# A change to a kernel

A Trainium2 kernel in raw Bass. Each change is traced through the code before it is run; then its result is given, and at the end why.

## The inputs

From the reference program:

~~~python
kernel_name = 'mk_sandwich_d1_jaxref_r4_b61a87'
_drawn_inputs = setup_inputs
def setup_inputs(seed: int=0):
    np.random.seed(seed)
    _w = jnp.asarray
    def _L0_attn_setup():
        import jax, jax.numpy as jnp
        import numpy as np
        N_IN = 256
        KSIZE = 31
        PAD_L = 30
        HEADS = 16
        key = jax.random.key(seed)
        k1, k2 = jax.random.split(key)
        B, T, C = (2, 512, N_IN)
        x = jax.random.normal(k1, (B, T, C), dtype=jnp.float32)
        w_lin = jax.random.normal(k2, (HEADS * KSIZE, C), dtype=jnp.float32) * (1.0 / np.sqrt(C))
        return {'x': x, 'w_lin': w_lin}
    _L0_attn_in = _L0_attn_setup()
    def _L0_ffn_setup():
        import jax, jax.numpy as jnp
        import numpy as np
        HIDDEN = 256
        MOE_FF = 128
        SHARED_FF = 704
        NUM_EXPERTS = 16
        TOP_K = 2
        NORM_TOPK = True
        key = jax.random.key(seed)
        ks = jax.random.split(key, 8)
        s = 0.02
        return {'layer_input': jax.random.normal(ks[0], (1, 512, HIDDEN), dtype=jnp.float32), 'gate_w': jax.random.normal(ks[1], (NUM_EXPERTS, HIDDEN), dtype=jnp.float32) * s, 'w_gate_up': jax.random.normal(ks[2], (NUM_EXPERTS, HIDDEN, 2 * MOE_FF), dtype=jnp.float32) * s, 'w_down': jax.random.normal(ks[3], (NUM_EXPERTS, MOE_FF, HIDDEN), dtype=jnp.float32) * s, 'shared_w_gate': jax.random.normal(ks[4], (SHARED_FF, HIDDEN), dtype=jnp.float32) * s, 'shared_w_up': jax.random.normal(ks[5], (SHARED_FF, HIDDEN), dtype=jnp.float32) * s, 'shared_w_down': jax.random.normal(ks[6], (HIDDEN, SHARED_FF), dtype=jnp.float32) * s, 'shared_gate_w': jax.random.normal(ks[7], (1, HIDDEN), dtype=jnp.float32) * s}
    _L0_ffn_in = _L0_ffn_setup()
    _d = {'L0_attn_x': _L0_attn_in['x'], 'L0_attn_w_lin': _L0_attn_in['w_lin'], 'L0_ffn_gate_w': _L0_ffn_in['gate_w'], 'L0_ffn_w_gate_up': _L0_ffn_in['w_gate_up'], 'L0_ffn_w_down': _L0_ffn_in['w_down'], 'L0_ffn_shared_w_gate': _L0_ffn_in['shared_w_gate'], 'L0_ffn_shared_w_up': _L0_ffn_in['shared_w_up'], 'L0_ffn_shared_w_down': _L0_ffn_in['shared_w_down'], 'L0_ffn_shared_gate_w': _L0_ffn_in['shared_gate_w']}
    _x0 = _d['L0_attn_x']
    _d['L0_attn_x'] = jax.random.normal(jax.random.fold_in(jax.random.key(seed), 1), (4, 2048, 256), dtype=_x0.dtype)
    del _x0
    return _d
def setup_inputs(seed=0):
    import zlib
    import numpy as np
    out = dict(_drawn_inputs(seed))
    spreads = {}
    factors = {}
    for name, (base, spread) in spreads.items():
        noise = np.random.default_rng([zlib.crc32(name.encode()), seed]).standard_normal(out[name].shape)
        drawn = base * np.exp(spread * noise) if base else spread * noise
        out[name] = jnp.asarray(drawn.astype(out[name].dtype))
    for name, factor in factors.items():
        out[name] = (out[name] * factor).astype(out[name].dtype)
    return out
~~~

## The kernel

This version passes the check below. Parts that the changes do not touch are left out, as marked.

~~~python
from contextlib import ExitStack
import concourse.bass as bass
from concourse import mybir
F32 = mybir.dt.float32
F32R = mybir.dt.float32r
BF16 = mybir.dt.bfloat16
U32 = mybir.dt.uint32
I32 = mybir.dt.int32
ALU = mybir.AluOpType
ACT = mybir.ActivationFunctionType
AX = mybir.AxisListType
P = 128
BATCH, SEQ, C = 4, 2048, 256
T = BATCH * SEQ
HEADS, KS, HC = 16, 31, 16
CC = C // P
J = 32
# ... lines 18 to 22 left out
MW = SLOT_C + HS
CB = 8
NCH = NB // CB
NT = T // P
FF, E, MF = 704, 16, 128
FT = 6
FL = FF - (FT - 1) * P
GW = 18
TOPK = 2
NBLK = T * TOPK // P + E - 1
SLOTS = (NBLK + 1) * P
NBK = NBLK + 1
EPS = 1e-5
def wait_apart(eng, passed, sem, value):
    eng.wait_ge(sem, value)
    eng.sem_inc(passed, 1)
def build_program(nc, x, xp, wd, gw, wsh, wdn, we, out):
    first_d = nc.dram_tensor("first_stores", [8, P, 4], F32).ap()
    xn_d = nc.dram_tensor("xn_scratch", [BATCH, NBB + 1, J, C], F32).ap()
    yn_d = nc.dram_tensor("yn_scratch", [NT, P, C], F32).ap()
    ynt_d = nc.dram_tensor("ynt_scratch", [NT, P, CC, P], F32).ap()
# ... lines 44 to 49 stand in the diff
        ident = sb("ident", [P, P])
        ones = sb("ones", [P, P])
        neg_half = sb("neg_half", [P, 4])
        eps = sb("eps", [P, 4])
        logits = sb("logits", [P, NT, GW])
        slots = sb("slots", [P, NT, TOPK], U32)
        share = sb("share", [P, NT, TOPK])
        shgate = sb("shgate", [P, NT])
        ids = sb("ids", [P, NBK], U32)
        block_expert = sb("block_expert", [1, NBK + 12], I32)
        banks = ctx.enter_context(nc.psum_tensor("bank", [P, 8, 512], F32))
        pb = [banks[:, i] for i in range(8)]
        top = TopTwo(nc, logits, sb, ctx.enter_context(nc.semaphore("top_step")))
        low = Area(ctx, nc, "low_parts", 4 * (CC * 2 * FF + FT * C))
        split = [sb("gh", [P, CC, 2 * FF], F32R), low.put("gl", [P, CC, 2 * FF], F32R, 0),
                 sb("dh", [P, FT, C], F32R), low.put("dl", [P, FT, C], F32R, 4 * CC * 2 * FF)]
        raw = low.put("graw", [P, CC, 2 * FF], F32, 0), low.put("draw", [P, FT, C], F32, 4 * CC * 2 * FF)
        sems = {n: ctx.enter_context(nc.semaphore("sh_" + n)) for n in Shared.SEMS}
        rows = Area(ctx, nc, "rows", 3 * 8192)
        turned = (rows.put("yt", [P, 2, 4, CC, P], F32, 0), rows.put("yh", [P, 2, CC, 512], F32R, 8192),
                  rows.put("yl", [P, 2, CC, 512], F32R, 16384))
        sh = Shared(nc, sems, split, turned, ynt_d, shgate, pb)
        attention(nc, x, xp, wd, gw, wsh, wdn, split, raw, rows, sems, turned, sh, xn_d, yn_d, ynt_d, x2_d, ident, ones, neg_half, eps, logits, top, banks, pb)
        work = Area(ctx, nc, "work", 3 * 8192)
        sh.work_in(work)
        yo = work.put("yo", [P, 8, C], F32, 16384)
        so = sb("so", [P, 4, C])
        s_kept = ctx.enter_context(nc.semaphore("kept"))
        x_full = ctx.enter_context(nc.semaphore("e_x_full"))
        yo_out = [ctx.enter_context(nc.semaphore(f"e_yo_out{k}")) for k in range(8)]
        xg_in = [ctx.enter_context(nc.semaphore(f"e_xg_in{k}")) for k in range(8)]
        with ExitStack() as inner:
            parts = Area(inner, nc, "expert_parts", 2 * E * 3 * C * 4)
            eh = parts.put("eh", [P, E, 3 * C], F32R, 0)
            el = parts.put("el", [P, E, 3 * C], F32R, E * 3 * C * 4)
# ... lines 85 to 91 stand in the diff
    def __init__(self, ctx, nc, name, size):
        self.nc, self.start = nc, -(-nc.sbuf_base // 32) * 32
        ctx.enter_context(nc.sbuf_tensor(name, [P, size // 4 + 8], F32))
    def put(self, name, shape, dt, at):
        return self.nc.alloc_sbuf_tensor_at(name, shape, dt, offset=self.start + at)
class TopTwo:
    EARLY = NT - 8
    def __init__(self, nc, logits, sb, s_step):
        self.nc, self.logits, self.s_step, self.steps = nc, logits, s_step, 0
        self.iota = sb("iota_i", [P, E], I32)
        self.rev = sb("rev", [P, E])
        self.best = sb("best", [P, TOPK, NT])
        self.which = sb("which", [P, TOPK, NT])
    def done(self, ve, ins):
        self.steps += 1
        ins.then_inc(self.s_step, 1)
        ve.wait_ge(self.s_step, self.steps)
# ... lines 109 to 111 left out
    def find(self, ve, lo, hi, pick, rest):
# ... lines 113 to 115 left out
        for k in range(TOPK):
# ... lines 117 to 119 left out
            self.done(ve, v.tensor_tensor(pick[:], src, self.over_experts(best, n), ALU.is_equal))
            self.done(ve, v.tensor_tensor(pick[:], pick[:], rv, ALU.mult))
            self.done(ve, v.tensor_reduce(which, pick[:], AX.X, ALU.max))
            if k == 0:
                self.done(ve, v.tensor_tensor(pick[:], rv, self.over_experts(which, n), ALU.is_equal))
                self.done(ve, v.scalar_tensor_tensor(rest[:], pick[:], -3e38, lg, ALU.mult, ALU.add))
# ... lines 126 to 140 left out
def attention(nc, x, xp, wd, gw, wsh, wdn, split, raw, rows, sems, turned, sh, xn_d, yn_d, ynt_d, x2_d, ident, ones, neg_half, eps, logits, top, banks, pb):
# ... lines 142 to 144 left out
    with ExitStack() as ctx:
        def sb(name, shape, dt=F32):
            return ctx.enter_context(nc.sbuf_tensor(name, shape, dt))
        def sem(name):
            return ctx.enter_context(nc.semaphore(name))
# ... lines 150 to 220 left out
        def _(sp):
            def load_x(n):
                sp.wait_ge(s["xn_ok"], n * 2 + 2)
                sp.dma_start(xt[:, n % 2], x_blk[n // NPR, :, bass.ds(n % NPR * 2, 2), :]).then_inc(s[f"x_in{n % 2}"], 16)
# ... lines 225 to 229 left out
            def load_xs(n):
                q = n % 2
                if n == 0:
                    wait_apart(sp, s["sp_passed"], s["padded"], 64)
                    wait_apart(sp, s["sp_passed"], s["places_ok"], PLACES)
# ... lines 235 to 243 left out
            def load_xr(n):
                sp.wait_ge(s["x2_ok"], n * 2 + 2)
                sp.dma_start(xr[:, n % 2], x_nat[bass.ds(n * 2, 2)].rearrange("t p c -> p t c")).then_inc(s[f"xr_in{n % 2}"], 16)
            def store_x2(n):
                sp.wait_ge(s["x2_ok"], n * 2 + 6)
                sp.dma_start(x2_d[bass.ds(n * 2, 2)].rearrange("t p c -> p t c"), x2[:, n % 2]).then_inc(s[f"x2_out{n % 2}"], 16)
            def store_yn(n):
                sp.wait_ge(s["yn_ok"], n * 2 + 6)
                sp.dma_start(yn_d[bass.ds(n * 2, 2)].rearrange("t p c -> p t c"), yn[:, n % 2]).then_inc(s[f"yn_out{n % 2}"], 16)
# ... lines 253 to 281 left out
        def _(po):
# ... lines 283 to 285 left out
            nc.gpsimd.memset(ident[:], 0.0).then_inc(s["consts"], 1)
            po.wait_ge(s["zeros"], 1)
            po.wait_ge(s["consts"], 3)
            nc.gpsimd.affine_select(out=ident[:], in_=ident[:], compare_op=ALU.not_equal, fill=1.0, base=0,
                                    pattern=[[-1, P]], channel_multiplier=1).then_inc(s["ident_ok"], 1)
            def places(i):
                if i == 0:
                    nc.gpsimd.memset(xbd[:, 0], 0.0).then_inc(s["places_ok"], 1)
                if i == 1:
                    nc.gpsimd.memset(xbd[:, 1], 0.0).then_inc(s["places_ok"], 1)
                if i == 2:
                    nc.gpsimd.memset(ones[:], 1.0).then_inc(s["consts"], 1)
                    nc.gpsimd.memset(mask[:], 1.0).then_inc(s["consts"], 1)
                    nc.gpsimd.iota(top.iota[:], pattern=[[-1, E]], base=E, channel_multiplier=0).then_inc(s["consts"], 1)
                    po.wait_ge(s["consts"], 6)
                    po.wait_ge(s["places_ok"], 2)
                if 3 <= i < 3 + HS:
                    k = i - 3
                    part = slice(32 * k, 32 * k + 32)
                    po.wait_ge(s["norm_ok"], i + 4)
                    nc.gpsimd.memset(xbd[part, :, :, SLOT_C + k:SLOT_C + k + 1, :], 1.0).then_inc(s["places_ok"], 1)
                    nc.gpsimd.affine_select(out=mask[part, 0], in_=mask[part, 0], compare_op=ALU.is_ge, fill=0.0, base=-2,
                                            pattern=[[-1, J]], channel_multiplier=1).then_inc(s["places_ok"], 1)
                    nc.gpsimd.affine_select(out=mask[part, 1], in_=mask[part, 1], compare_op=ALU.is_ge, fill=0.0, base=0,
                                            pattern=[[1, J]], channel_multiplier=-1).then_inc(s["places_ok"], 1)
                    po.wait_ge(s["places_ok"], 5 + 4 * k)
                    nc.gpsimd.affine_select(out=mask[part, 1], in_=mask[part, 1], compare_op=ALU.is_ge, fill=0.0, base=J - 2,
                                            pattern=[[-1, J]], channel_multiplier=1).then_inc(s["places_ok"], 1)
                    po.wait_ge(s["places_ok"], 6 + 4 * k)
            def scales(n, q, mv_, rstd_, shift_, k, lo, hi):
                w = hi - lo
                nc.gpsimd.tensor_tensor(rstd_[:, q, lo:hi], mv_[:, q, lo:hi, 1], eps[:, 0:w], ALU.add).then_inc(s[f"var{k}_ok"], 1)
                nc.gpsimd.tensor_tensor(shift_[:, q, lo:hi], zero[:, 0:w], mv_[:, q, lo:hi, 0], ALU.subtract).then_inc(s[f"var{k}_ok"], 1)
                po.wait_ge(s[f"var{k}_ok"], n * 2 + 2)
                nc.gpsimd.tensor_tensor(rstd_[:, q, lo:hi], rstd_[:, q, lo:hi], neg_half[:, 0:w], ALU.pow).then_inc(s[f"dev{k}_ok"], 1)
                po.wait_ge(s[f"dev{k}_ok"], n + 1)
                nc.gpsimd.tensor_tensor(shift_[:, q, lo:hi], shift_[:, q, lo:hi], rstd_[:, q, lo:hi], ALU.mult).then_inc(s[f"norm{k}_ok"], 1)
            def scales1(n):
                po.wait_ge(s["mv_ok"], n * 2 + 2)
                scales(n, n % 2, mv, rstd, shift, "", 0, 2)
            def scales23(h, i):
                if i < NCH:
                    po.wait_ge(s["mv2_ok"], (h * NCH + i) * 2 + 2)
                if i >= 2:
                    po.wait_ge(s["mv3_ok"], (h * NCH + i - 2) * 2 + 2)
                scales(h * (NCH + 2) + i, i % 2, mv2, rstd2, shift2, 2, 0 if i < NCH else 2, 4 if i >= 2 else 2)
            def residual(n):
                q = n % 2
                po.wait_ge(s[f"xr_in{q}"], n // 2 * 16 + 16)
                if n > 1:
                    po.wait_ge(s[f"x2_out{q}"], n // 2 * 16)
                    po.wait_ge(s["yn_ok"], n * 2 + 2)
                for t in range(2):
                    po.wait_ge(s["z_ok"], n * 2 + t + 1)
                    nc.gpsimd.tensor_tensor(x2[:, q, t], av[:, q, t], xr[:, q, t], ALU.add).then_inc(s["x2_ok"], 1)
            def taps_step(h, i):
# ... lines 342 to 344 left out
                if h == 0 and 9 <= i < 13:
                    part = slice((i - 9) % 2 * FF, (i - 9) % 2 * FF + FF)
                    po.wait_ge(s["g_hi"], i - 8)
                    nc.gpsimd.tensor_tensor(gl[:, (i - 9) // 2, part], graw[:, (i - 9) // 2, part],
                                            gh[:, (i - 9) // 2, part].bitcast(F32), ALU.subtract)
                if h == 0 and 13 <= i < 16:
                    po.wait_ge(s["g_hi"], i - 8)
# ... lines 352 to 357 left out
            po.sem_inc(s["x2_ok"], 4)
            flow(taps_step, product_step)
        @block.vector
        def _(ve):
# ... lines 362 to 388 left out
            def masked(n):
# ... lines 390 to 392 left out
                if n == 0:
                    wait_apart(ve, s["ve_passed"], s["places_ok"], PLACES)
                ve.wait_ge(s["pso_full"], n + 1)
                for g in range(NG):
                    nc.vector.tensor_tensor(
                        am[:, q, g],
                        probs[:, bass.ds(i * CB, CB), g, None, :].to_broadcast([P, CB, 2, J]),
                        mask[:, None].to_broadcast([P, CB, 2, J]), ALU.mult).then_inc(s["am_ok"], 1)
            def divided(n):
                q = n % 2
                for t in range(2):
# ... lines 404 to 409 left out
                    nc.vector.tensor_tensor(
# ... lines 411 to 413 left out
                        ALU.mult).then_inc(s["av_ok"], 1)
# ... lines 415 to 446 left out
            ve.wait_ge(s["lg_ok"], top.EARLY + 2)
# ... lines 448 to 539 left out
        def _(pe):
# ... lines 541 to 543 left out
            def turn_x(n):
                if n == NPR:
                    pe.wait_ge(s["av_ok"], (NCH - 1) * 2 + 4)
                for u in range(2):
# ... lines 548 to 550 left out
                    for c in range(CC):
                        ins = nc.tensor.transpose(psx[u][:, c * P:(c + 1) * P], xn[:, n % 2, u, c * P:(c + 1) * P], ident[:])
                    ins.then_inc(s["psx_full"], 1)
            def taps(n):
# ... lines 555 to 557 left out
                for u in range(2):
# ... lines 559 to 562 left out
                    for c in range(CC):
                        if n == 0:
                            pe.wait_ge(s["w_lo"], c + 1)
                        for a, w in ((xth, wh), (xth, wl), (xtl, wh)):
                            ins = nc.tensor.matmul(psl[q][u][:], a[:, q, u, c * P:(c + 1) * P],
# ... lines 568 to 570 left out
                    ins.then_inc(s["psl_full"], 1)
            def turn_e(n):
                for u in range(2):
                    pe.wait_ge(s["exp_ok"], n * 2 + u + 1)
                    for g in range(NG):
                        ins = nc.tensor.transpose(pse[u][:, g * P:(g + 1) * P],
                                                  ew[:, n % 2, u, g].rearrange("p k r -> p (k r)"), ident[:])
                    ins.then_inc(s["pse_full"], 1)
            def products(n, t):
# ... lines 580 to 582 left out
                for g in range(NG):
                    pe.wait_ge(s["am_ok"], n * NG + g + 1)
                    for side in range(2):
                        for b in range(CB // 2):
                            e = t * (CB // 2) + b
                            ins = nc.tensor.matmul(pso[q][t][J * b:J * b + J, g * MW:(g + 1) * MW],
                                                   am[:, q, g, e, side], xbd[:, q, e + side, :, g],
                                                   start=(g == 0 and side == 0), stop=(g == NG - 1 and side == 1),
                                                   skip_group_check=True)
                if t == 1:
                    ins.then_inc(s["pso_full"], 1)
            def turn_yn(n):
                for t in range(2):
# ... lines 596 to 598 left out
                    for c in range(CC):
                        ins = nc.tensor.transpose(psy[t][:, c * P:(c + 1) * P], yn[:, n % 2, t, c * P:(c + 1) * P], ident[:])
                    ins.then_inc(s["psy_full"], 1)
            def router(n):
# ... lines 603 to 605 left out
                for t in range(2):
                    for c in range(CC):
                        ins = nc.tensor.matmul(psy[t][:, 0:GW], ynt[:, n % 2, t, c], gws[:, c, :],
                                               start=(c == 0), stop=(c == CC - 1))
                    ins.then_inc(s["psg_full"], 1)
# ... lines 611 to 614 left out
            def product_step(h, i):
                at(h, i - 6, router)
                at(h, i, lambda n: products(n, 0))
                at(h, i - 5, turn_yn)
                at(h, i, lambda n: products(n, 1))
                if h == 1 and NCH + 2 <= i < NCH + 6:
                    part = i - NCH - 2
                    if part % 2 == 0:
                        pe.wait_ge(s["av_ok"], HALVES * NCH * 2 + part)
# ... lines 624 to 630 stand in the diff
    def __init__(self, nc, sems, split, turned, ynt_d, shgate, pb):
        self.nc, self.ynt_d, self.shgate, self.pb = nc, ynt_d, shgate, pb
        self.gh, self.gl, self.dh, self.dl = split
        self.yt, self.yh, self.yl = turned
        self.s = sems
    def work_in(self, area):
        self.sg = area.put("sg", [P, 2, 512], F32, 0)
        self.hf = area.put("hf", [P, 2, 512], F32, 4096)
        self.hh = area.put("hh", [P, 4, 512], F32R, 8192)
        self.hl = area.put("hl", [P, 4, 512], F32R, 16384)
    @staticmethod
    def size(m):
        return P if m < FT - 1 else FL
    @staticmethod
    def result(n, t):
        bank = 4 if n < FIRST else 4 + 2 * (n % 2)
# ... lines 647 to 649 left out
    def silu(self, act, n, m):
        f, k = self.size(m), m % 2
        act.wait_ge(self.s["gu_full"], n * FT + m + 1)
        self.nc.scalar.activation(self.sg[0:f, k], self.pb[2 * k][0:f, :], ACT.Silu).then_inc(self.s["sg_ok"], 1)
    def inner_high(self, act, n, m):
        f, k, g = self.size(m), m % 2, (m + FT * n) % 4
        act.wait_ge(self.s["hf_ok"], n * FT + m + 1)
        self.nc.scalar.activation(self.hh[0:f, g], self.hf[0:f, k], ACT.Copy).then_inc(self.s["hh_ok"], 1)
    def leave(self, act, n, to):
        act.wait_ge(self.s["dn_full"], n + 1)
        for t in range(4):
            o, done = to(t)
            bank, part = self.result(n, t)
            self.nc.scalar.activation(o, self.pb[bank][:, None, part], ACT.Copy,
# ... lines 664 to 666 left out
    def gated(self, ve, n, m):
        f, k = self.size(m), m % 2
        ve.wait_ge(self.s["sg_ok"], n * FT + m + 1)
        up = self.pb[2 * k + 1][:] if m < FT - 1 else self.pb[2 * k][FL:2 * FL, :]
        self.nc.vector.tensor_tensor(self.hf[0:f, k], self.sg[0:f, k], up, ALU.mult).then_inc(self.s["hf_ok"], 1)
    def inner_low(self, ve, n, m):
        f, k, g = self.size(m), m % 2, (m + FT * n) % 4
        ve.wait_ge(self.s["hh_ok"], n * FT + m + 1)
# ... lines 675 to 677 left out
    def gate_up(self, pe, n, m, halves=(0, 1)):
# ... lines 679 to 681 left out
        if n * FT + m > 1:
            pe.wait_ge(self.s["hf_ok"], n * FT + m - 1)
        for half in halves if m < FT - 1 else (0,):
            col = (2 * m + half) * P
            j = 0
            for c in range(CC):
                for w, y in ((self.gh, self.yh), (self.gh, self.yl), (self.gl, self.yh)):
                    ins = self.nc.tensor.matmul(self.pb[2 * k + half][:], w[:, c, col:col + P], y[:, n % 2, c, :],
                                                start=(j == 0), stop=(j == 5))
                    j += 1
        if 1 in halves:
            ins.then_inc(self.s["gu_full"], 1)
    def down(self, pe, n, m):
        g = (m + FT * n) % 4
        pe.wait_ge(self.s["hl_ok"], n * FT + m + 1)
        terms = ((self.hh, self.dh), (self.hh, self.dl), (self.hl, self.dh))
        if m == FT - 1:
            terms = terms[0:2]
        for t in range(4):
            bank, part = self.result(n, t)
            o = self.pb[bank][:, part]
            for j, (a, w) in enumerate(terms):
                ins = self.nc.tensor.matmul(o, a[:, g, t * P:(t + 1) * P], w[:, m, :],
                                            start=(m == 0 and t % 2 == 0 and j == 0), stop=(m == FT - 1 and j == 1),
                                            skip_group_check=True)
        if m == FT - 1:
            ins.then_inc(self.s["dn_full"], 1)
    def products(self, pe, lo, hi, between):
# ... lines 710 to 712 left out
        for n in range(lo, hi):
            for m in range(FT):
                if m + 2 < FT:
                    self.gate_up(pe, n, m + 2)
                elif n + 1 < hi:
                    self.gate_up(pe, n + 1, m + 2 - FT)
# ... lines 719 to 726 left out
                            yh[:, n % 2].bitcast(F32).rearrange("p c (t n) -> p t c n", t=4),
                            ALU.subtract).then_inc(sems["yl_ok"], 1)
def load_turned(eng, sems, yt, ynt_d, n):
    if n > 1:
        eng.wait_ge(sems["yl_ok"], n - 1)
    eng.dma_start(yt[:, n % 2], ynt_d[n * 4:n * 4 + 4].rearrange("t p c n -> p t c n")).then_inc(sems[f"yt_in{n % 2}"], 16)
# ... lines 733 to 747 stand in the diff
    with ExitStack() as ctx:
        def sb(name, shape, dt=F32):
            return ctx.enter_context(nc.sbuf_tensor(name, shape, dt))
# ... lines 751 to 761 stand in the diff
        edge = sb("edge", [P, E + 1])
        cnt = sb("cnt", [P, E])
        nblk = sb("nblk", [P, E])
        cblk = sb("cblk", [P, E])
        base = sb("base", [P, E])
        slot_f = sb("slot_f", [P, TOPK, NT])
        row_f = sb("row_f", [P, TOPK, NT])
        blk_f = sb("blk_f", [P, TOPK, NT])
# ... lines 770 to 772 left out
        def by_tile(name, at, dt=F32):
            return parts.put(name, [P, NT, E], dt, at)
        def by_expert(name, at):
            return parts.put(name, [P, E, NT], F32, at)
        hot = [by_tile(f"hot{k}", half_l + 4096 * k) for k in range(TOPK)]
        cs, ones_l, upto = by_expert("cs", half_l + 8192), by_expert("ones_l", half_l + 12288), by_expert("upto", half_l + 16384)
        pos = by_tile("pos", half_l + 20480)
        both = by_tile("both", half_h, F32R)
        at = by_tile("at", half_h + 4096)
        below = parts.put("below", [P, P], F32, half_h + 8192)
        below_r = parts.put("below_r", [P, P], F32R, half_h + 8704)
# ... lines 784 to 793 stand in the diff
            def load_expert(e):
                if e > 1:
                    sp.wait_ge(s["e_lo"], e - 1)
                sp.dma_start(eraw[:, e % 2:e % 2 + 1], we[e:e + 1].rearrange("e p w -> p e w")).then_inc(s[f"e_in{e % 2}"], 16)
            for n in range(FIRST):
                for m in range(FT):
                    k = n * FT + m
                    if m == 1:
                        load_turned(sp, sems, turned[0], ynt_d, n + 2)
                    if m == 3 and n > 0:
                        sp.wait_ge(s["so_ok"], n * 4)
                        sp.dma_start(sh_d[n * 4 - 4:n * 4].rearrange("t p c -> p t c"), so[:]).then_inc(s_kept, 16)
                    if k in LOAD_AT:
                        load_expert(LOAD_AT[k])
            sp.wait_ge(s["so_ok"], FIRST * 4)
            sp.dma_start(sh_d[FIRST * 4 - 4:FIRST * 4].rearrange("t p c -> p t c"), so[:]).then_inc(s_kept, 16)
        @block.gpsimd
        def _(po):
            nc.gpsimd.iota(blk_i[:], pattern=[[P, NBT]], base=0, channel_multiplier=1).then_inc(s["iota_ok"], 1)
            nc.gpsimd.memset(below[:], 1.0).then_inc(s["below_ok"], 1)
            nc.gpsimd.memset(ones_l[:], 1.0).then_inc(s["iota_ok"], 1)
# ... lines 815 to 832 stand in the diff
        def _(act):
            act.preload_act_table(ACT.Silu)
            nc.scalar.activation(ones_r[:], ones[:], ACT.Copy)
            act.wait_ge(s["below_ok"], 2)
            nc.scalar.activation(below_r[:], below[:], ACT.Copy).then_inc(s["below_ok"], 1)
            def exponents():
# ... lines 839 to 843 left out
            def leave(n):
                if n > 0:
                    act.wait_ge(s_kept, n * 16)
                sh.leave(act, n, lambda t: (so[:, t:t + 1], s["so_ok"]))
            for n in range(FIRST):
                for m in range(FT):
                    k = n * FT + m
# ... lines 851 to 858 left out
                    if k in COPY_AT:
                        e = COPY_AT[k]
                        act.wait_ge(s[f"e_in{e % 2}"], e // 2 * 16 + 16)
                        nc.scalar.activation(eh[:, e:e + 1], eraw[:, e % 2:e % 2 + 1], ACT.Copy).then_inc(s["e_hi"], 1)
        def leave_last(act):
            act.wait_ge(s_kept, (FIRST - 1) * 16)
            sh.leave(act, FIRST - 1, lambda t: (so[:, t:t + 1], s["so_ok"]))
        @block.vector
        def _(ve):
            v = nc.vector
            def done(ins):
                top.done(ve, ins)
# ... lines 871 to 873 left out
            def chosen():
# ... lines 875 to 877 left out
                v.tensor_tensor(both[:], hot[0][:], hot[1][:], ALU.add).then_inc(s["both_ok"], 1)
            def weights():
                ve.wait_ge(s["exp_ok"], 2)
                done(v.tensor_scalar(den[:], gap[:], -1.0, -1.0, ALU.mult, ALU.add))
                done(v.reciprocal(share[:, :, 0], den[:]))
                done(v.tensor_tensor(share[:, :, 1], gap[:], share[:, :, 0], ALU.mult))
                done(v.tensor_scalar(zs[:], zs[:], -1.0, -1.0, ALU.mult, ALU.add))
                done(v.reciprocal(shgate[:], zs[:]))
            def counts():
                half = NT // 2
                ve.wait_ge(s["sums_ok"], 2)
                ve.wait_ge(s["iota_ok"], 4)
                done(v.tensor_copy(cs[:, :, 0:half], pb[6][:].rearrange("p (t e) -> p e t", e=E)))
                v.tensor_copy(cs[:, :, half:NT], pb[7][:].rearrange("p (t e) -> p e t", e=E)).then_inc(s["cs_ok"], 1)
                ve.wait_ge(s["cs_ok"], 1)
                done(v.tensor_tensor_scan(upto[:].rearrange("p e t -> p (e t)"), ones_l[:].rearrange("p e t -> p (e t)"),
                                          cs[:].rearrange("p e t -> p (e t)"), 0.0, ALU.mult, ALU.add))
            def bases():
                done(v.memset(edge[:, 0:1], 0.0))
                done(v.tensor_copy(edge[:, 1:E + 1], upto[:, :, NT - 1]))
                done(v.tensor_tensor(cnt[:], edge[:, 1:E + 1], edge[:, 0:E], ALU.subtract))
                done(v.tensor_scalar(nblk[:], cnt[:], 1.0 / P, (P - 1.0) / (2 * P), ALU.mult, ALU.add))
                done(v.tensor_scalar(nblk[:], nblk[:], 8388608.0, 8388608.0, ALU.add, ALU.subtract))
                done(v.tensor_tensor_scan(cblk[:], ones_l[:, 0, 0:E], nblk[:], 0.0, ALU.mult, ALU.add))
                done(v.tensor_tensor(base[:], cblk[:], nblk[:], ALU.subtract))
                done(v.scalar_tensor_tensor(base[:], base[:], float(P), edge[:, 0:E], ALU.mult, ALU.subtract))
            def before():
                done(v.tensor_tensor(upto[:], upto[:], cs[:], ALU.subtract))
                done(v.tensor_tensor(upto[:], upto[:], base[:, :, None].to_broadcast([P, E, NT]), ALU.add))
            def places():
                half = NT // 2
                ve.wait_ge(s["sums_ok"], 4)
                for k in range(2):
                    done(v.tensor_tensor(pos[:, half * k:half * k + half], pb[6 + k][:].rearrange("p (t e) -> p t e", e=E),
                                         upto[:, :, half * k:half * k + half].rearrange("p e t -> p t e"), ALU.add))
            def slots_of(k):
                done(v.tensor_tensor(at[:], hot[k][:], pos[:], ALU.mult))
                done(v.tensor_reduce(slot_f[:, k], at[:], AX.X, ALU.add))
                done(v.tensor_copy(slots[:, :, k], slot_f[:, k]))
# ... lines 917 to 925 stand in the diff
                done(v.tensor_tensor(passed[:], cblk[:, None, :].to_broadcast([P, NBT, E]),
# ... lines 927 to 944 stand in the diff
                for m in range(FT):
                    k = n * FT + m
# ... lines 947 to 959 stand in the diff
                    if k == 1:
                        chosen()
                    if k == 3:
                        counts()
                    if k == 4:
                        bases()
# ... lines 966 to 971 left out
                        slots_of(0)
                    if k == 8:
                        slots_of(1)
                    if k == 9:
                        rows_and_blocks()
                        block_columns()
# ... lines 978 to 1001 stand in the diff
                    pe.wait_ge(s["below_ok"], 3)
                    pe.wait_ge(s["both_ok"], 1)
                    sums(ones_r)
                if k == 4:
                    pe.wait_ge(s["cs_ok"], 1)
                    sums(below_r)
                if k == 11:
                    pe.wait_ge(s["bcol_ok"], 1)
# ... lines 1010 to 1017 stand in the diff
                    pe.sem_inc(x_full, 8)
                    pe.wait_ge(sems["hf_ok"], FIRST * FT - 1)
                    for b in range(2):
                        pe.wait_ge(xg_in[b], 16)
                        for c in range(CC):
                            ins = nc.tensor.transpose(pb[b][:, c * P:(c + 1) * P], xg[:, b, c * P:(c + 1) * P], ident[:])
                        ins.then_inc(x_full, 1)
            sh.products(pe, 0, FIRST, between)
        return leave_last
def experts(nc, block, sh, leave_last, sems, eh, el, xg, xg_in, x_full, yo, yo_out, s_kept, ids, first_d, yn_d, yg_d, ident, ones, block_expert, pb):
    with ExitStack() as ctx:
        def sb(name, shape, dt=F32):
            return ctx.enter_context(nc.sbuf_tensor(name, shape, dt))
        def sem(name):
            return ctx.enter_context(nc.semaphore(name))
# ... lines 1033 to 1040 left out
        names = "xh_ok xl_ok gu_full sg_ok hm_ok ht_full hh_ok hl_ok y_full yo_ok".split()
        s = {n: sem("e_" + n) for n in names}
        s["x_full"] = x_full
        px, pg, ph, py = pb[0:2], pb[2:4], pb[4:6], pb[6:8]
        AHEAD = R - 2
        FROM = 2
        TO = FROM + (NBK - AHEAD - FROM) // R * R
        def steps(eng, step, first=0):
# ... lines 1049 to 1053 left out
            for n in range(TO, NBK + 2):
# ... lines 1055 to 1057 left out
        def parts(n, r, *work):
# ... lines 1059 to 1062 left out
        def _(sp):
# ... lines 1064 to 1067 left out
            for k in range(R):
                sp.dma_start(first_d[k], ones[:, 0:4]).then_inc(yo_out[k], 16)
            steps(sp, lambda n, r: parts(n, r, (-2, store)))
            for k in range(R):
                sp.wait_ge(yo_out[k], 16 + NBK // R * 16)
        @block.gpsimd
        def _(po):
            po.wait_ge(sems["e_lo"], E)
            for b in range(R // 2, NBK):
                if b >= R:
                    po.wait_ge(s["x_full"], b + 1)
                gather_rows(nc, rows(b % R), yn_d, ids, b).then_inc(xg_in[b % R], 16)
        @block.tensor
        def _(pe):
            def turn_x(b, r):
                pe.wait_ge(xg_in[r], (b - r) * (16 // R) + 16)
                for c in range(CC):
                    ins = nc.tensor.transpose(px[r % 2][:, c * P:(c + 1) * P], rows(r)[:, c * P:(c + 1) * P], ident[:])
                ins.then_inc(s["x_full"], 1)
# ... lines 1087 to 1091 left out
            def gate_up(b, r):
# ... lines 1093 to 1095 left out
                for c in range(CC):
                    for a, w in ((xh, eh), (xh, el), (xl, eh)):
                        ins = nc.tensor.matmul(pg[r % 2][:, 0:2 * MF], a[:, r % 2, c * P:(c + 1) * P],
# ... lines 1099 to 1102 left out
                ins.then_inc(s["gu_full"], 1)
            def turn_h(b, r):
                pe.wait_ge(s["hm_ok"], b + 3)
                nc.tensor.transpose(ph[r % 2][:, 0:P], hm[:, r % 2], ident[:]).then_inc(s["ht_full"], 1)
            def down(b, r):
# ... lines 1108 to 1110 left out
                for j, (a, w) in enumerate(((hh, eh), (hh, el), (hl, eh))):
                    ins = nc.tensor.matmul(py[r % 2][:, 0:C], a[:, r % 2], w[:, bass.ds(e, 1), 2 * C:3 * C],
                                           start=(j == 0), stop=(j == 2))
                ins.then_inc(s["y_full"], 1)
            find(0)
            gate_up(0, 0)
            pe.wait_ge(sems["so_ok"], FIRST * 4)
            for n in range(NBK + 2):
                parts(n, n % R, (2, turn_x), (-1, turn_h), (1, gate_up), (-2, down))
        @block.scalar
        def _(act):
            def x_high(b, r):
                act.wait_ge(s["x_full"], b + 1 + R)
# ... lines 1124 to 1135 left out
            steps(act, lambda n, r: parts(n, r, (2, x_high), (-1, h_high), (1, silu)))
        @block.vector
        def _(ve):
# ... lines 1139 to 1143 left out
            def gated(b, r):
                ve.wait_ge(s["sg_ok"], b + 1)
                nc.vector.tensor_tensor(hm[:, r % 2], sg[:, r % 2], pg[r % 2][:, MF:2 * MF], ALU.mult).then_inc(s["hm_ok"], 1)
# ... lines 1147 to 1150 left out
                ve.wait_ge(s["y_full"], b + 1)
                ve.wait_ge(yo_out[r], (b - r) * (16 // R) + 16)
                nc.vector.tensor_copy(yo[:, r], py[r % 2][:, 0:C]).then_inc(s["yo_ok"], 1)
            steps(ve, lambda n, r: parts(n, r, (2, x_low), (-1, h_low), (1, gated), (-2, leave)), -2)
def shared_and_combine(nc, block, sh, yo_out, sems, split, turned, ynt_d, x2_d, yg_d, s_kept, sh_d, neg_half, eps, slots, share, shgate, out, pb):
    out_t = out.rearrange("a (n p) c -> (a n) p c", p=P)
# ... lines 1157 to 1166 stand in the diff
            kept += not own
    order += [(CHUNKS - 1) * 2, (CHUNKS - 1) * 2 + 1]
    UNITS = len(order)
    place = {unit: i for i, unit in enumerate(order)}
    steps = [(n, m) for n in range(FIRST, CHUNKS) for m in range(FT)]
    behind = {at: k + (6 if sums_at[at] % 2 == 0 else 5) for k, at in enumerate(steps) if at in sums_at}
# ... lines 1173 to 1175 left out
    with ExitStack() as ctx:
        def sb(name, shape, dt=F32):
            return ctx.enter_context(nc.sbuf_tensor(name, shape, dt))
        y = sb("cy", [P, R, 2, TOPK, C])
# ... lines 1180 to 1184 left out
        names = "so_ok s1_ok s2_ok s3_ok st_ok mv_ok var_ok dev_ok z_ok o_ok".split()
# ... lines 1186 to 1190 left out
        def _(sp):
            for i in range(UNITS + 4):
                if i < UNITS:
# ... lines 1194 to 1196 left out
                    if unit < EARLY:
                        if i == 0:
                            sp.wait_ge(s_kept, FIRST * 16)
                        sp.dma_start(ff[:, r], sh_d[2 * unit:2 * unit + 2].rearrange("t p c -> p t c")).then_inc(s[f"in{r}"], 16)
# ... lines 1201 to 1209 left out
        def _(po):
            for k in range(8):
                po.wait_ge(yo_out[k], 16 + NBK // 8 * 16)
            def gather(i):
                r, unit = i % R, order[i]
                if i >= R:
                    po.wait_ge(s["s2_ok"], (i - R) * 2 + 2)
                for t in range(2):
                    for j in range(TOPK):
                        nc.gpsimd.indirect_dma_start(out=y[:, r, t, j], out_offset=None, in_=yg_d,
                                                     in_offset=bass.IndirectOffsetOnAxis(ap=slots[:, 2 * unit + t, j:j + 1], axis=0)
                                                     ).then_inc(s[f"y_in{r}"], 16)
            def scales(i):
                r = i % R
                po.wait_ge(s["mv_ok"], i * 2 + 4)
                nc.gpsimd.tensor_tensor(rstd[:, r:r + 2], mv[:, r:r + 2, :, 1], eps[:].rearrange("p (a b) -> p a b", a=2), ALU.add
                                        ).then_inc(s["var_ok"], 1)
                po.wait_ge(s["var_ok"], i // 2 + 1)
# ... lines 1228 to 1264 left out
        def _(ve):
            def sums(i):
# ... lines 1267 to 1270 left out
                for t in range(2):
# ... lines 1272 to 1274 left out
                    nc.vector.scalar_tensor_tensor(ff[:, r, t], y[:, r, t, 0], share[:, k:k + 1, 0], ff[:, r, t],
                                                   ALU.mult, ALU.add).then_inc(s["s1_ok"], 1)
                for t in range(2):
                    k = 2 * unit + t
                    ve.wait_ge(s["s1_ok"], i * 2 + t + 1)
                    nc.vector.scalar_tensor_tensor(ff[:, r, t], y[:, r, t, 1], share[:, k:k + 1, 1], ff[:, r, t],
                                                   ALU.mult, ALU.add).then_inc(s["s2_ok"], 1)
# ... lines 1282 to 1287 left out
            def routed_sums(i):
                r = i % R
                ve.wait_ge(s[f"y_in{r}"], (i // R + 1) * 64)
                for t in range(2):
                    k = 2 * order[i] + t
                    nc.vector.tensor_scalar(ff[:, r, t], y[:, r, t, 0], share[:, k, 0:1], None, ALU.mult).then_inc(s["s1_ok"], 1)
                for t in range(2):
                    k = 2 * order[i] + t
                    ve.wait_ge(s["s1_ok"], i * 2 + t + 1)
                    nc.vector.scalar_tensor_tensor(ff[:, r, t], y[:, r, t, 1], share[:, k:k + 1, 1], ff[:, r, t],
                                                   ALU.mult, ALU.add).then_inc(s["s2_ok"], 1)
            def last_sums(i):
                r, first = i % R, i * 2 - UNITS * 2 + 4
                ve.wait_ge(sems["dn_full"], CHUNKS)
                for t in range(2):
# ... lines 1303 to 1305 left out
                    nc.vector.scalar_tensor_tensor(ff[:, r, t], pb[bank][:, part], shgate[:, k:k + 1], ff[:, r, t],
                                                   ALU.mult, ALU.add).then_inc(s["s3_ok"], 1)
# ... lines 1308 to 1313 left out
            def finish(i):
# ... lines 1315 to 1317 left out
                for t in range(2):
                    ve.wait_ge(s["z_ok"], i * 2 + t + 1)
                    nc.vector.scalar_tensor_tensor(x2[:, r, t], ff[:, r, t], rstd[:, r, t:t + 1], x2[:, r, t],
                                                   ALU.mult, ALU.add).then_inc(s["o_ok"], 1)
            for n in range(FIRST, CHUNKS):
                for m in range(FT):
# ... lines 1324 to 1330 left out
                    if (n, m) == (FIRST, 0):
                        for k in range(8):
                            ve.wait_ge(yo_out[k], 16 + NBK // 8 * 16)
# ... lines 1334 to 1376 left out
~~~

## The check

Each version is built for the chip and then run in the instruction-level simulator with its race detector on. The run must end, and the outputs must be finite and agree with the reference within bounds. A version can fail by a data race, a semaphore race, a deadlock, NaN or inf, wrong values, a read of memory that it has not written, or a refusal by the build. The simulator fills memory that was never written with NaN and refuses most reads of bytes that still belong to an earlier tile.

## Change 1, to the kernel above

~~~diff
--- before.py
+++ after.py
@@ -44,6 +44,7 @@
     x2_d = nc.dram_tensor("x2_scratch", [NT, P, C], F32).ap()
     sh_d = nc.dram_tensor("shared_scratch", [4 * FIRST, P, C], F32).ap()
     yg_d = nc.dram_tensor("expert_rows", [SLOTS, C], F32).ap()
+    list_d = nc.dram_tensor("token_list", [P, NBK], U32).ap()
     with ExitStack() as ctx:
         def sb(name, shape, dt=F32):
             return ctx.enter_context(nc.sbuf_tensor(name, shape, dt))
@@ -85,7 +86,7 @@
             xg = inner.enter_context(nc.sbuf_tensor("xg", [P, 4, C], F32))
             block = ctx.enter_context(nc.Block())
             leave_last = route_and_share(nc, block, sh, sems, we, split, parts, eh, el, xg, xg_in, turned, ynt_d, yn_d, logits, slots, share, shgate, ids,
-                            block_expert, ident, ones, top, so, s_kept, sh_d, x_full, pb)
+                            block_expert, ident, ones, top, so, s_kept, sh_d, list_d, x_full, pb)
             experts(nc, block, sh, leave_last, sems, eh, el, xg, xg_in, x_full, yo, yo_out, s_kept, ids, first_d, yn_d, yg_d, ident, ones, block_expert, pb)
         shared_and_combine(nc, block, sh, yo_out, sems, split, turned, ynt_d, x2_d, yg_d, s_kept, sh_d, neg_half, eps, slots, share, shgate, out, pb)
 class Area:
@@ -624,7 +625,7 @@
                     sh.gate_up(pe, 0, part // 2, (part % 2,))
             flow(taps_step, product_step)
 CHUNKS = T // 512
-FIRST = 7
+FIRST = 8
 LATER = CHUNKS - FIRST
 class Shared:
     SEMS = "yt_in0 yt_in1 yh_ok yl_ok gu_full sg_ok hf_ok hh_ok hl_ok dn_full so_ok e_lo".split()
@@ -733,15 +734,13 @@
 def gather_rows(nc, to, yn_d, ids, b):
     return nc.gpsimd.indirect_dma_start(out=to, out_offset=None, in_=yn_d.rearrange("n p c -> (n p) c"),
                                         in_offset=bass.IndirectOffsetOnAxis(ap=ids[:, b:b + 1], axis=0))
-GROUP = 5
 LISTS = NT * TOPK
-GROUPS = -(-LISTS // GROUP)
-LIST_FROM = 10
-COPY_AT = {4 + 2 * e: e for e in range(13)} | {36: 13, 38: 14, 40: 15}
-LOW_AT = {5 + 2 * e: e for e in range(13)} | {37: 13, 39: 14, 41: 15}
-LOAD_AT = {2 * e: e for e in range(15)} | {38: 15}
+BATCHED = 16
+COPY_AT = {4 + 2 * e: e for e in range(E)}
+LOW_AT = {5 + 2 * e: e for e in range(E)}
+LOAD_AT = {2 * e: e for e in range(E)}
 def route_and_share(nc, block, sh, sems, we, split, parts, eh, el, xg, xg_in, turned, ynt_d, yn_d, logits, slots, share, shgate, ids,
-                    block_expert, ident, ones, top, so, s_kept, sh_d, x_full, pb):
+                    block_expert, ident, ones, top, so, s_kept, sh_d, list_d, x_full, pb):
     NBT = -(-NBK // P)
     LATE = NT - top.EARLY
     rev, best = top.rev, top.best
@@ -751,11 +750,8 @@
         eraw = sb("eraw", [P, 2, 3 * C])
         blk_i = sb("blk_i", [P, NBT], I32)
         blk = sb("blk", [P, NBT])
-        col_i = sb("col_i", [P, NBK], I32)
-        col = sb("col", [P, NBK], BF16)
-        ids_f = sb("ids_f", [P, NBK])
-        own_i = sb("own_i", [P, 2], I32)
-        own = sb("own", [P, 2])
+        token = sb("token", [P, NT], I32)
+        place = sb("place", [P, TOPK, NT], U32)
         gap = sb("gap", [P, NT])
         den = sb("den", [P, NT])
         zs = sb("zs", [P, NT])
@@ -784,10 +780,8 @@
         ones_r = parts.put("ones_r", [P, P], F32R, half_h + 9216)
         pick = parts.put("pick", [P, LATE, E], F32, half_h + 9728)
         rest = parts.put("rest", [P, LATE, E], F32, half_h + 10240)
-        in_row = parts.put("in_row", [P, 2 * GROUP, P], BF16, 15 * 3 * C * 4)
-        in_blk = parts.put("in_blk", [P, 2 * GROUP, 2, NBK], BF16, (E + 13) * 3 * C * 4)
         names = """e_in0 e_in1 e_hi iota_ok below_ok gap_ok exp_ok both_ok sums_ok cs_ok bcol_ok turn_ok
-            rows_ok listed_ok rowed_ok taken_ok ids_ok""".split()
+            places_ok listed0 listed1 cleared ids_in""".split()
         s = {n: ctx.enter_context(nc.semaphore("r_" + n)) for n in names} | {n: sems[n] for n in ("so_ok", "e_lo")}
         @block.sync
         def _(sp):
@@ -815,18 +809,24 @@
             po.wait_ge(s["below_ok"], 1)
             nc.gpsimd.affine_select(out=below[:], in_=below[:], compare_op=ALU.is_gt, fill=0.0, base=0,
                                     pattern=[[1, P]], channel_multiplier=-1).then_inc(s["below_ok"], 1)
-            nc.gpsimd.iota(col_i[:], pattern=[[1, NBK]], base=0, channel_multiplier=0).then_inc(s["iota_ok"], 1)
-            nc.gpsimd.iota(own_i[:], pattern=[[0, 2]], base=0, channel_multiplier=1).then_inc(s["iota_ok"], 1)
-            for g in range(GROUPS):
-                if g == 0:
-                    po.wait_ge(s["rows_ok"], 1)
-                if g > 1:
-                    po.wait_ge(s["taken_ok"], g - 1)
-                for j in range(g * GROUP, min(g * GROUP + GROUP, LISTS)):
-                    t, k, w = j // TOPK, j % TOPK, j % (2 * GROUP)
-                    ins = nc.gpsimd.tensor_scalar(in_row[:, w], col[:, 0:P], row_f[:, k, t:t + 1], None, ALU.is_equal)
-                ins.then_inc(s["rowed_ok"], 1)
-            po.wait_ge(s["ids_ok"], 1)
+            nc.gpsimd.iota(token[:], pattern=[[P, NT]], base=0, channel_multiplier=1).then_inc(s["iota_ok"], 1)
+            nc.gpsimd.memset(ids[:], 0).then_inc(s["iota_ok"], 1)
+            po.wait_ge(s["iota_ok"], 4)
+            nc.gpsimd.dma_start(list_d, ids[:]).then_inc(s["cleared"], 16)
+            po.wait_ge(s["cleared"], 16)
+            po.wait_ge(s["places_ok"], 1)
+            for j in range(LISTS):
+                t, k = j // TOPK, j % TOPK
+                batch = j // BATCHED
+                if j % BATCHED == 0 and batch > 1:
+                    po.wait_ge(s[f"listed{batch % 2}"], batch // 2 * BATCHED * 16)
+                nc.gpsimd.indirect_dma_start(out=list_d.rearrange("p (b o) -> (p b) o", o=1),
+                                             out_offset=bass.IndirectOffsetOnAxis(ap=place[:, k, t:t + 1], axis=0),
+                                             in_=token[:, t:t + 1], in_offset=None).then_inc(s[f"listed{batch % 2}"], 16)
+            for q in range(2):
+                po.wait_ge(s[f"listed{q}"], LISTS // 2 * 16)
+            nc.gpsimd.dma_start(ids[:], list_d).then_inc(s["ids_in"], 16)
+            po.wait_ge(s["ids_in"], 16)
             for b in range(4):
                 gather_rows(nc, xg[:, b], yn_d, ids, b).then_inc(xg_in[b], 16)
         @block.scalar
@@ -917,9 +917,8 @@
             def rows_and_blocks():
                 done(v.tensor_scalar(blk_f[:], slot_f[:], 1.0 / P, -(P - 1.0) / (2 * P), ALU.mult, ALU.add))
                 done(v.tensor_scalar(blk_f[:], blk_f[:], 12582912.0, 12582912.0, ALU.add, ALU.subtract))
-                done(v.tensor_copy(own[:], own_i[:]))
-                done(v.tensor_copy(col[:], col_i[:]))
-                v.scalar_tensor_tensor(row_f[:], blk_f[:], -float(P), slot_f[:], ALU.mult, ALU.add).then_inc(s["rows_ok"], 1)
+                done(v.scalar_tensor_tensor(row_f[:], blk_f[:], -float(P), slot_f[:], ALU.mult, ALU.add))
+                v.scalar_tensor_tensor(place[:], row_f[:], float(NBK), blk_f[:], ALU.mult, ALU.add).then_inc(s["places_ok"], 1)
             def block_columns():
                 done(v.tensor_copy(blk[:], blk_i[:]))
                 done(v.memset(block_expert[:, NBK:], 0))
@@ -927,18 +926,8 @@
                                      blk[:, :, None].to_broadcast([P, NBT, E]), ALU.is_le))
                 done(v.tensor_reduce(bcol[:], passed[:], AX.X, ALU.add))
                 v.tensor_scalar(bcol[:], bcol[:], float(E - 1), None, ALU.min).then_inc(s["bcol_ok"], 1)
-            def listed(g):
-                if g > 1:
-                    ve.wait_ge(s["taken_ok"], g - 1)
-                for j in range(g * GROUP, min(g * GROUP + GROUP, LISTS)):
-                    t, k, w = j // TOPK, j % TOPK, j % (2 * GROUP)
-                    v.tensor_scalar(in_blk[:, w, 0], col[:], blk_f[:, k, t:t + 1], float(t), ALU.is_equal, ALU.mult)
-                    ins = v.tensor_scalar(in_blk[:, w, 1], col[:], blk_f[:, k, t:t + 1], own[:, 0:1], ALU.is_equal, ALU.mult)
-                ins.then_inc(s["listed_ok"], 1)
             def expert_low(e):
                 ve.wait_ge(s["e_hi"], e + 1)
-                if e == 13:
-                    ve.wait_ge(s["taken_ok"], GROUPS)
                 v.tensor_tensor(el[:, e:e + 1], eraw[:, e % 2:e % 2 + 1], eh[:, e:e + 1].bitcast(F32),
                                 ALU.subtract).then_inc(s["e_lo"], 1)
             for n in range(FIRST):
@@ -947,13 +936,6 @@
                     sh.gated(ve, n, m)
                     if m == 3:
                         sh.split_low(ve, n + 1)
-                    if k in LOW_AT and k > 34:
-                        expert_low(LOW_AT[k])
-                    if k == LIST_FROM + GROUPS + 1:
-                        ve.wait_ge(s["taken_ok"], GROUPS)
-                        done(v.tensor_copy(ids_f[:], pb[6][:, NBK:2 * NBK]))
-                        v.scalar_tensor_tensor(ids[:], pb[6][:, 0:NBK], float(P), ids_f[:], ALU.mult, ALU.add
-                                               ).then_inc(s["ids_ok"], 1)
                     sh.inner_low(ve, n, m)
                     if k == 0:
                         choose()
@@ -978,24 +960,14 @@
                     if k == 13:
                         ve.wait_ge(s["turn_ok"], 1)
                         done(v.tensor_copy(block_expert[:, 0:NBK], pb[7][0:1, 0:NBK]))
-                    if k in LOW_AT and k < 34:
+                    if k in LOW_AT:
                         expert_low(LOW_AT[k])
-                    if 0 <= k - LIST_FROM < GROUPS:
-                        listed(k - LIST_FROM)
         @block.tensor
         def _(pe):
             hb = both[:].rearrange("p t e -> p (t e)")
             def sums(of):
                 for k in range(2):
                     nc.tensor.matmul(pb[6 + k][:], of[:], hb[:, 512 * k:512 * k + 512], start=True, stop=True).then_inc(s["sums_ok"], 1)
-            def take(g):
-                pe.wait_ge(s["listed_ok"], g + 1)
-                pe.wait_ge(s["rowed_ok"], g + 1)
-                for j in range(g * GROUP, min(g * GROUP + GROUP, LISTS)):
-                    w = j % (2 * GROUP)
-                    ins = nc.tensor.matmul(pb[6][:, 0:2 * NBK], in_row[:, w], in_blk[:, w].rearrange("p v w -> p (v w)"),
-                                           start=(j == 0), stop=(j == LISTS - 1), skip_group_check=True)
-                ins.then_inc(s["taken_ok"], 1)
             def between(n, m):
                 k = n * FT + m
                 if k == 2:
@@ -1010,8 +982,6 @@
                     for c in range(NBT):
                         ins = nc.tensor.matmul(pb[7][0:1, c * P:(c + 1) * P], bcol[:, c:c + 1], ident[:], start=True, stop=True)
                     ins.then_inc(s["turn_ok"], 1)
-                if 0 <= k - LIST_FROM - 1 < GROUPS:
-                    take(k - LIST_FROM - 1)
                 if m == 0 and n > 0:
                     pe.wait_ge(s["so_ok"], n * 4)
                 if k == FIRST * FT - 1:
@@ -1157,10 +1127,9 @@
     R, AHEAD = 8, 4
     EARLY = FIRST * 2
     OPEN = 3
-    MORE = (FIRST + 2, FIRST + 4, FIRST + 6)
     order, sums_at, kept = [], {}, 0
     for n in range(FIRST, CHUNKS):
-        for m in range(FT - OPEN, FT) if n == FIRST else (0, 2, 3, 5) if n in MORE else (0, 2, 3) if n == CHUNKS - 1 else (2, 3, 5):
+        for m in range(FT - OPEN, FT) if n == FIRST else (0, 2, 3) if n == CHUNKS - 1 else (0, 2, 3, 5):
             own = n > FIRST and m in (2, 3)
             sums_at[n, m] = len(order)
             order.append((n - 1) * 2 + m - 2 if own else kept)
~~~

### Trace

1. The hunks in order.
 - `list_d`: DRAM [128, NBK] U32, passed to `route_and_share`.
 - `FIRST` 7→8.
 - `GROUP`, `GROUPS`, `LIST_FROM` go; `BATCHED = 16`; `COPY_AT`, `LOW_AT`, `LOAD_AT` become regular for all 16 experts.
 - `col_i`, `col`, `ids_f`, `own_i`, `own`, `in_row`, `in_blk` go; `token` I32 [128,64] and `place` U32 [128,2,64] arrive.
 - Five semaphores go (`rows_ok`, `listed_ok`, `rowed_ok`, `taken_ok`, `ids_ok`) and five arrive.
 - GpSimd: clears `list_d`, scatters 128 columns, reads `ids` back.
 - Vector: `place` written; `listed`, the ids evacuation and the late branch go.
 - PE: `take` (bank 6) goes.
 - Combine: `MORE` goes, and every middle chunk uses (0, 2, 3, 5).

2. Constants. T = 8192, NT = 64, LISTS = 128, NBK = 128 + 15 + 1 = 144, CHUNKS = 16. `list_d` has 18432 words. `place` gives row*144 + block, at most 127*144 + 142 = 18430, exact in fp32 and in bounds. Viewed as `(p b) o`, word row*144 + block is `list_d[row, block]`, which the read-back puts in `ids[row, block]`. The gather uses `ids[:, b:b+1]`, so the layout agrees.

3. Values. `token` from `pattern=[[P, NT]]`, multiplier 1, is 128t + p, the row of `yn_d` as `(n p)`. Unused slots stay 0 from `memset(ids[:], 0)` and the clear. Block 143 is all zeros and gathers token 0, which is finite. Nothing the diff removed wrote other padding: the old matmul also gave 0.

4. `iota_ok`: `blk_i`, `ones_l`, `token`, `ids` make 4. The vector wait in `counts` is still 4. GpSimd waits for 4 before the clear reads `ids` and before any DMA reads `token`; `cleared` 16 precedes the scatters. `place` is covered by `places_ok` 1, attached to the write itself. Its input `row_f` passes through `done`, so the vector read-after-write has its wait.

5. Scatter semaphores. Batches 0 and 1 issue freely. Batch 2 waits `listed0 >= 256`, when exactly 16 DMAs have been issued on it. Batch 3 waits `listed1 >= 256`. Batch 7 waits `listed1 >= 3*256 = 768`, with 48 issued. The end waits both for 1024 = 64*16. Each value equals everything issued on that semaphore, so no later DMA can fill the count.

6. Do unordered scatters collide in DRAM? Sixteen to 32 are in flight with nothing between them. Each (token, choice) has its own slot, since `slots` comes from running counts plus block-aligned bases, and slot→(row, block)→word is one to one. The Trainium skill's DMA page demands unique indices within one DMA and gives no order between DMAs; these addresses are disjoint. That page also says writes under 512 B cost a read-modify-write, and these are 4 B; whether neighbouring words are modelled as touched is not shown. A detector that took the whole of `list_d` as each scatter's footprint would object. This stays the main risk.

7. Operand legality. `token` is I32 and `list_d` is U32. The same page permits a cast on GpSimd DMAs, and values are nonnegative, so either reading keeps them. The offset tile is U32 like `slots`. Whether the builder insists on equal dtypes in the indirect form is not shown.

8. Read-back. `ids` is rewritten after `cleared`, and gathers wait `ids_in` 16. Later gathers in `experts` follow on the same issuing engine. `token` and `place` are freed for `experts`: its first scalar write waits `x_full` 9, which PE raises after `xg_in`, issued after every scatter landed. Ordered.

9. Expert schedule. Load e at k = 2e waits `e_lo` e−1, supplied by low(e−2) at k = 2e+1; copy at 2e+4, low at 2e+5. For e = 15: load 30, low(13) 31, copy 34, low 35, inside 48 steps. Sync next needs `load_turned(7)` (k = 31), split at k = 38 and 39. No cycle. The removed `taken_ok` wait guarded only `in_blk` over `el` 13, now gone. `upto` and `pos` in the upper `el` area finish before k = 9. Lines defining `half_l`, `half_h` are left out, but experts up to 12 keep their times.

10. PE banks. Bank 6 now serves only `sums`; `bcol` uses bank 7 at k = 11, after `places` read it through the `bcol_ok` chain. No replacement write needed a wait from `take`.

11. `FIRST = 8` and banks. Chunk 7 uses 4 and 5; `leave_last` empties them and PE waits `so_ok` 32 before the expert loop. Chunk 8 again maps to 4 (8 % 2 = 0), chunk 9 to 6. Banks 4 and 5 served `ph`; the last expert `down` consumes `hh` and `hl`, both made from `ph`. That wait lies in left-out lines, though such data cannot be used correctly without it. `(m + FT*n) % 4` and the counts use n generally.

12. Kept stores: `s_kept` reaches 8*16; `leave_last` waits 7*16; combine waits 8*16. Consistent.

13. Order of units. Chunk 8 gives i = 0..2, chunks 9 to 14 give 4 each (24), chunk 15 gives 3: 30, plus 30 and 31, so 32. Own units are (n−1)*2 + {0,1} for n = 9..15: 16..29. Kept: 3 + 12 + 1 = 16, exactly 0..15 = EARLY. All 32 appear once.

14. Does the denser order break a ring of 8? Pairs sit in neighbouring steps: i = 2 at step 5, i = 3 at step 6, both finishing at 11; i = 4, 5 at steps 8, 9, both at 14. i = 8 is summed at step 14, i = 0 finishes at step 9. The last units 28 and 29 sit at m = 2, 3 as before. The ring holds.

15. Space: 1456 bytes or so of named tensors leave and 768 arrive. Semaphores balance.

16. Weighing. No printed line yields a fault. The riskiest access is the set of concurrent 4-byte scatters into `list_d`, closed by unique `place` values and the two waits for `LISTS // 2 * 16` before the read-back. A build refusal over I32 to U32 or a whole-tensor race report is possible, not shown. The forecast is a pass.

Verdict before the run: it passes the check (chance of passing: 75 in 100).

### Result

The version passed the check. It also gave the right result on a Trainium2 chip.

## Why change 1 passed

A near version failed with a semaphore race:

~~~text
SemaphoreRace: Pool (I-8117) waits for semaphore $207 r_listed >= 16, which can be met by Pool (I-8069) (incremented it to 16) and also by Pool (I-8114) (incremented it to 256): on hardware the wait may pass after either.
~~~

From that version to this one:

~~~diff
--- before.py
+++ after.py
@@ -736,4 +736,5 @@
                                         in_offset=bass.IndirectOffsetOnAxis(ap=ids[:, b:b + 1], axis=0))
 LISTS = NT * TOPK
+BATCHED = 16
 COPY_AT = {4 + 2 * e: e for e in range(E)}
 LOW_AT = {5 + 2 * e: e for e in range(E)}
@@ -781,5 +782,5 @@
         rest = parts.put("rest", [P, LATE, E], F32, half_h + 10240)
         names = """e_in0 e_in1 e_hi iota_ok below_ok gap_ok exp_ok both_ok sums_ok cs_ok bcol_ok turn_ok
-            places_ok listed cleared ids_in""".split()
+            places_ok listed0 listed1 cleared ids_in""".split()
         s = {n: ctx.enter_context(nc.semaphore("r_" + n)) for n in names} | {n: sems[n] for n in ("so_ok", "e_lo")}
         @block.sync
@@ -817,10 +818,12 @@
             for j in range(LISTS):
                 t, k = j // TOPK, j % TOPK
-                if j >= 16:
-                    po.wait_ge(s["listed"], (j - 15) * 16)
+                batch = j // BATCHED
+                if j % BATCHED == 0 and batch > 1:
+                    po.wait_ge(s[f"listed{batch % 2}"], batch // 2 * BATCHED * 16)
                 nc.gpsimd.indirect_dma_start(out=list_d.rearrange("p (b o) -> (p b) o", o=1),
                                              out_offset=bass.IndirectOffsetOnAxis(ap=place[:, k, t:t + 1], axis=0),
-                                             in_=token[:, t:t + 1], in_offset=None).then_inc(s["listed"], 16)
-            po.wait_ge(s["listed"], LISTS * 16)
+                                             in_=token[:, t:t + 1], in_offset=None).then_inc(s[f"listed{batch % 2}"], 16)
+            for q in range(2):
+                po.wait_ge(s[f"listed{q}"], LISTS // 2 * 16)
             nc.gpsimd.dma_start(ids[:], list_d).then_inc(s["ids_in"], 16)
             po.wait_ge(s["ids_in"], 16)
~~~

The scatter loop could break most easily at its throttle, because up to 32 indirect DMAs are in flight and complete in no fixed order. The near version put all its scatters on one semaphore. Before scatter 16 it waited for `(j - 15) * 16`, which is 16, with 256 already issued. The message names I-8069, which raised `r_listed` to 16, and I-8114, which raised it to 256. Sixteen scatters stood behind a wait for one scatter's worth.

This version keeps two semaphores and waits only for everything issued on one. Batch 2 waits `listed0` for 1 * 16 * 16 = 256, with exactly 16 scatters on it, while batch 1 counts on `listed1`. Batch 7 waits `listed1` for 768, with 48 issued. The closing waits ask each for `LISTS // 2 * 16` = 1024 = 64 * 16 before `ids` is read back. The line that keeps it right is `po.wait_ge(s[f"listed{batch % 2}"], batch // 2 * BATCHED * 16)`.

The rule comes from the message and from the Trainium skill's page on DMA: when DMAs in flight share a semaphore, a wait below the issued total can be filled by a later one's increments, unless these are ordered after the increments that the wait counts. The scatters need no data order among themselves, since each `place` is a distinct word; the clear before them and the read-back after them keep their waits.

The trace in hindsight. The forecast was right. Step 5 decided it; its 256, 768 and 1024 recount correctly.

Step 9 is false in "guarded only `in_blk` over `el` 13": `in_blk` took 10 * 2 * 144 * 2 = 5760 bytes against 3072 per expert, so it reached into `el` 14. Other `taken_ok` waits guarded buffer reuse and the `ids` evacuation.

Step 10 is false in "Bank 6 now serves only `sums`": that holds within the routing phase, but `py` is `pb[6:8]` and chunk 9 uses bank 6, as step 11 says.

The result settles the doubts of steps 6 and 7: the concurrent 4-byte scatters raised no race, and I32 into U32 was accepted. Steps 8, 9 and 11 rested partly on left-out lines.

To carry over. When many DMAs are throttled through semaphores, check at each wait that its value equals everything issued so far on that semaphore, or that each issued increment it does not count is ordered after those it counts; any other DMAs allowed to stay in flight must count on another one.
